# A change to a kernel

A Trainium2 kernel in Tile. Each change is traced through the code before it is run; then its result is given, and at the end why.

## The kernel

This version passes the check below.

~~~python
from contextlib import ExitStack
import concourse.bass as bass
import concourse.tile as tile
from concourse import mybir
from concourse.bass import ts
from concourse.masks import make_identity
from concourse._compat import with_exitstack
F32 = mybir.dt.float32
AF = mybir.ActivationFunctionType
ALU = mybir.AluOpType
AX = mybir.AxisListType
P = 128
N_HEADS = 16
TOP_K = 2
LN_EPS = 1e-5
DIV_EPS = 1e-8
@with_exitstack
def layer_kernel(
    ctx: ExitStack,
    tc: tile.TileContext,
    x: bass.AP,
    wqT: bass.AP,
    wkT: bass.AP,
    wvT: bass.AP,
    woT: bass.AP,
    bq: bass.AP,
    bk: bass.AP,
    bv: bass.AP,
    w_router: bass.AP,
    ebias: bass.AP,
    w_gate: bass.AP,
    w_up: bass.AP,
    w_down: bass.AP,
    a_gate: bass.AP,
    b_gate: bass.AP,
    a_up: bass.AP,
    b_up: bass.AP,
    a_down: bass.AP,
    b_down: bass.AP,
    out: bass.AP,
):
    nc = tc.nc
    PSUM = bass.MemoryType.PSUM
    DRAM = bass.MemoryType.DRAM
    EN = mybir.EngineType
    ctx.enter_context(tc.manual_schedule(engines={EN.PE, EN.DVE, EN.Activation, EN.Pool}))
    NT, D = x.shape
    DFF = w_gate.shape[1]
    E = w_router.shape[1]
    LR = a_gate.shape[1]
    RANK = LR // (E + 1)
    ER = E * RANK
    SCALE = 1.0 / RANK
    DK = D // N_HEADS
    HPC = P // DK
    NC = D // P
    NTILE = NT // P
    TB = 512
    TPB = TB // P
    NBATCH = 2
    TPBATCH = NTILE // NBATCH
    BT = NT // NBATCH
    FULL = DFF // P
    NP = FULL // 2
    REST = DFF - FULL * P
    RC = slice(FULL * P, DFF)
    SG = P // 32
    HD = D // 2
    UT = TB // 2
    NQ = UT // P
    NPQ = NC // 2
    def by_chunk(w):
        return w.rearrange("(c p) n -> p c n", p=P)
    def pool(stack, name, bufs=1, **k):
        return stack.enter_context(tc.tile_pool(name=name, bufs=bufs, reuse_waits="tile", **k))
    const = pool(ctx, "const")
    dram = ctx.enter_context(tc.tile_pool(name="dram", bufs=1, space=DRAM))
    slots = pool(ctx, "slots")
    def slot(k, shape, name):
        return slots.tile([P, *shape], F32, tag=f"s{k}", name=name)
    h_dram = [[dram.tile([2, P, 4, UT], F32, name=f"h_dram{b}_{j}") for j in range(NP)] for b in range(NBATCH)]
    r_dram = [dram.tile([2, REST, 2, UT], F32, name=f"r_dram{b}") for b in range(NBATCH)]
    q_dram = [[dram.tile([2, P, 4, UT], F32, name=f"q_dram{b}_{j}") for j in range(NPQ)] for b in range(NBATCH)]
    kvo_dram = [dram.tile([P, NC, D], F32, name=f"kvo_dram{b}") for b in range(NBATCH)]
    ffn_stack = ExitStack()
    ffn = pool(ffn_stack, "ffn")
    xnT = [[slot(2 * b + i, [2, BT], f"xnT{b}_{i}") for i in range(2)] for b in range(NBATCH)]
    def xt(b, c, cols):
        return xnT[b][c // 2][:, c % 2, cols]
    p2_stack = ExitStack()
    p2 = pool(p2_stack, "p2")
    p2w = pool(p2_stack, "p2w", bufs=2)
    p1_stack = ExitStack()
    p1 = pool(p1_stack, "p1", side="right")
    p1w = pool(p1_stack, "p1w", bufs=2, side="right")
    ident = const.tile([P, P], F32, name="ident")
    make_identity(nc, ident)
    x_sb = {}
    x_ring = slot(9, [4, D], "x_ring")
    def load_x(i):
        x_sb[i] = x_ring[:, i % 4, :]
        nc.sync.dma_start(out=x_sb[i], in_=x[ts(i, P), :])
    wk_sb = p1.tile([P, NC, D + E], F32, name="wk_sb")
    load_x(0)
    load_x(1)
    nc.scalar.dma_start(out=wk_sb[:, :, D:], in_=by_chunk(w_router))
    bk_sb = p1.tile([P, D], F32, name="bk_sb")
    nc.scalar.dma_start(out=bk_sb, in_=bk.partition_broadcast(P))
    for c in range(NC):
        nc.sync.dma_start(out=wk_sb[:, c, 0:D], in_=wkT[ts(c, P), :])
    load_x(2)
    load_x(3)
    a_in = p1.tile([P, NC, 2, LR], F32, name="a_in")
    for i, a in enumerate((a_gate, a_up)):
        nc.sync.dma_start(out=a_in[:, :, i, :], in_=by_chunk(a))
    ad_sb = const.tile([P, FULL + 1, LR], F32, name="ad_sb")
    nc.sync.dma_start(out=ad_sb[:, 0:FULL, :], in_=by_chunk(a_down[0 : FULL * P, :]))
    nc.sync.dma_start(out=ad_sb[0:REST, FULL, :], in_=a_down[RC, :])
    eb_sb = p2.tile([P, E], F32, name="eb_sb")
    nc.sync.dma_start(out=eb_sb, in_=ebias.partition_broadcast(P))
    bv_sb = p1.tile([P, NC], F32, name="bv_sb")
    with nc.allow_non_contiguous_dma("one column for each chunk"):
        nc.sync.dma_start(out=bv_sb, in_=bv.rearrange("(c p) -> p c", p=P))
    bq_sb = p2.tile([P, NC], F32, name="bq_sb")
    nc.sync.dma_start(out=bq_sb, in_=bq)
    n_sa = 2 * NC + FULL + 1
    n_sat = (n_sa + SG - 1) // SG
    sat = const.tile([P, n_sat, P], F32, name="sat")
    sa = p2.tile([P, n_sat * SG, 32], F32, name="sa")
    ones = p1.tile([P, P], F32, name="ones")
    nc.gpsimd.memset(ones, 1.0)
    ksd = []
    for b in range(NBATCH):
        t = p2.tile([P, 2, NC, 32], F32, name=f"ksd{b}")
        nc.gpsimd.memset(t, 0.0)
        ksd.append(t)
    nc.gpsimd.memset(sa, 0.0)
    agu_sb = p2.tile([P, NC, 2 * ER], F32, name="agu_sb")
    def gather_factors():
        for i in range(2):
            nc.gpsimd.tensor_copy(sa[:, i * NC : (i + 1) * NC, 0:RANK], a_in[:, :, i, ER:LR])
            nc.gpsimd.tensor_copy(agu_sb[:, :, i * ER : (i + 1) * ER], a_in[:, :, i, 0:ER])
        nc.gpsimd.tensor_copy(sa[:, 2 * NC : 2 * NC + FULL, 0:RANK], ad_sb[:, 0:FULL, ER:LR])
        nc.gpsimd.tensor_copy(sa[0:REST, 2 * NC + FULL, 0:RANK], ad_sb[0:REST, FULL, ER:LR])
    before = p2.tile([P, E, E], F32, name="before")
    nc.gpsimd.memset(before, 0.0)
    for e in range(1, E):
        nc.gpsimd.memset(before[:, e, 0:e], 1.0)
    spread = p2.tile([P, 2, P], F32, name="spread")
    def make_spread():
        for c in range(SG):
            rows = slice(c * 32, (c + 1) * 32)
            for g in range(2):
                nc.gpsimd.tensor_copy(
                    spread[rows, g, :].rearrange("p (h k) -> p h k", k=DK),
                    ident[rows, :]
                    .rearrange("p (c h j) -> p c h j", h=HPC, j=32 // HPC)[:, c, :, 4 * g : 4 * g + 1]
                    .to_broadcast([32, HPC, DK]),
                )
    mv = p1.tile([P, NTILE, nc.vector.BN_AGGR_DIM], F32, name="mv")
    rstd = p1.tile([P, NTILE], F32, name="rstd")
    wT = [const.tile([P, BT], F32, name=f"wT{b}") for b in range(NBATCH)]
    psum1 = ExitStack()
    ps_kv_pool = pool(psum1, "ps_kv", space=PSUM)
    ps_pool = [pool(psum1, "ps1", bufs=4, space=PSUM)]
    def bank(name, shape=None):
        return ps_pool[0].tile(shape or [P, TB], F32, tag="ps", name=name)
    def stats(first, n):
        for i in range(first, first + n):
            st = p1w.tile([P, nc.vector.BN_STATS_DIM], F32, tag="st", name=f"st{i}")
            nc.vector.bn_stats(out=st, in_=x_sb[i])
            nc.vector.bn_aggr(out=mv[:, i, :], in_=st)
        sl = slice(first, first + n)
        ve = p1w.tile([P, TPB], F32, tag="ve", name=f"ve{first}")[:, 0:n]
        nc.vector.tensor_scalar_add(ve, mv[:, sl, 1], LN_EPS)
        sd = p1w.tile([P, TPB], F32, tag="sd", name=f"sd{first}")[:, 0:n]
        nc.scalar.activation(sd, ve, AF.Sqrt)
        r0 = p1w.tile([P, TPB], F32, tag="r0", name=f"r0{first}")[:, 0:n]
        nc.vector.reciprocal(r0, sd)
        nt = p1w.tile([P, TPB], F32, tag="nt", name=f"nt{first}")[:, 0:n]
        nc.vector.tensor_mul(nt, r0, r0)
        nc.vector.tensor_mul(nt, nt, ve)
        nc.vector.tensor_scalar(nt, nt, -0.5, 1.5, ALU.mult, ALU.add)
        nc.vector.tensor_mul(rstd[:, sl], r0, nt)
    xns = {}
    def norm(i):
        xns[i] = p1w.tile([P, D], F32, tag="xn", name=f"xn{i}", bufs=4)
        nc.vector.tensor_scalar(
            xns[i], x_sb[i], mv[:, i, 0:1], rstd[:, i : i + 1], ALU.subtract, ALU.mult
        )
    def transpose_x(i):
        pt = bank(f"pt{i}", [P, NC, P])
        for c in range(NC):
            nc.tensor.transpose(pt[:, c, :], xns[i][:, ts(c, P)], ident)
        for k in range(2):
            nc.scalar.copy(xnT[i // TPBATCH][k][:, :, ts(i % TPBATCH, P)], pt[:, 2 * k : 2 * k + 2, :])
    lg = {}
    def project_k(i):
        cols = ts(i % TPBATCH, P)
        pk = [bank(f"pk{i}_{s}", [P, HD + s * E]) for s in range(2)]
        for c in range(NC):
            for s in range(2):
                nc.tensor.matmul(
                    pk[s], xt(i // TPBATCH, c, cols), wk_sb[:, c, s * HD : (s + 1) * HD + s * E],
                    start=(c == 0), stop=(c == NC - 1),
                )
        g, t = i // TPB, i % TPB
        if t == 0:
            lg[g] = p2.tile([P, TPB, E], F32, tag="lg", name=f"lg{g}", bufs=2)
        nc.scalar.copy(lg[g][:, t, :], pk[1][:, HD:])
        kt = p1w.tile([P, D], F32, tag="kt", name=f"kt{i}")
        for s in range(2):
            nc.vector.tensor_add(kt[:, ts(s, HD)], pk[s][:, 0:HD], bk_sb[:, ts(s, HD)])
        ek = p1w.tile([P, D], F32, tag="ek", name=f"ek{i}")
        nc.vector.tensor_scalar_min(ek, kt, 0.0)
        nc.scalar.activation(ek, ek, AF.Exp)
        return kt, ek
    def elu_k(kt, ek):
        nc.vector.scalar_tensor_tensor(kt, kt, 0.0, ek, ALU.max, ALU.add)
    def accumulate(i, pg, ksum, xn, kt):
        j = i % TPBATCH
        if j == 0:
            nc.gpsimd.tensor_copy(ksum, kt)
        else:
            nc.gpsimd.tensor_add(ksum, ksum, kt)
        for m in range(NC):
            nc.tensor.matmul(pg[m], xn[:, ts(m, P)], kt, start=(j == 0), stop=(j == TPBATCH - 1))
    class Finish:
        def __init__(self, b, pg, ksum):
            self.b, self.pg, self.ksum = b, pg, ksum
        def copies(self):
            self.gt = slot(7, [NC, D], f"gt{self.b}")
            for m in range(NC):
                nc.scalar.copy(self.gt[:, m, :], self.pg[m])
        def sums(self):
            pr = bank(f"pr{self.b}")
            nc.tensor.matmul(pr, ones, self.ksum, start=True, stop=True)
            self.ksr = p1.tile([P, D], F32, tag="ksr", name=f"ksr{self.b}")
            nc.scalar.copy(self.ksr, pr)
            pc = bank(f"pc{self.b}", [P, NC])
            for c in range(NC):
                nc.tensor.matmul(pc[:, c : c + 1], self.ksum[:, ts(c, P)], ones[:, 0:1], start=True, stop=True)
            for h in range(HPC):
                rows = slice(h * DK, (h + 1) * DK)
                for g in range(2):
                    nc.vector.tensor_copy(
                        ksd[self.b][rows, g, :, 8 * h + 4 * g : 8 * h + 4 * g + 4],
                        pc[rows, :].unsqueeze(2).to_broadcast([DK, NC, 4]),
                    )
        def values(self):
            self.kvd = p1.tile([P, NC, P], F32, tag="kvd", name=f"kvd{self.b}")
            nc.gpsimd.memset(self.kvd, 0.0)
            pv = bank(f"pv{self.b}", [P, NC, P])
            for c in range(NC):
                for m in range(NC):
                    nc.tensor.matmul(
                        pv[:, c, :], wv_sb[:, m, ts(c, P)], self.gt[:, m, ts(c, P)], start=(m == 0), stop=(m == NC - 1)
                    )
            for c in range(NC):
                for h in range(HPC):
                    rows = slice(h * DK, (h + 1) * DK)
                    at = slice(c * P + h * DK, c * P + (h + 1) * DK)
                    nc.vector.scalar_tensor_tensor(
                        self.kvd[rows, c, rows], self.ksr[rows, at], bv_sb[rows, c : c + 1], pv[rows, c, rows],
                        ALU.mult, ALU.add,
                    )
        def outputs(self):
            for c in range(NC):
                po = bank(f"pko{self.b}_{c}")
                nc.tensor.matmul(po, self.kvd[:, c, :], wo_sb[:, c, :], start=True, stop=True)
                nc.scalar.copy(self.gt[:, c, :], po)
            nc.sync.dma_start(out=kvo_dram[self.b], in_=self.gt)
    def shared_factors(i):
        pa = bank(f"psa{i}")
        nc.tensor.matmul(
            pa[:, 0:P], sa[:, i * SG : (i + 1) * SG, :].rearrange("p s r -> p (s r)"), ident, start=True, stop=True
        )
        nc.scalar.mul(sat[:, i, :], pa[:, 0:P], SCALE)
    def route(n):
        sc = p2.tile([P, TPB, E], F32, tag="sc", name=f"sc{n}")
        nc.scalar.activation(sc, lg[n], AF.Sigmoid)
        bi = p2.tile([P, TPB, E], F32, tag="bi", name=f"bi{n}")
        nc.vector.tensor_add(bi, sc, eb_sb.unsqueeze(1).to_broadcast([P, TPB, E]))
        sh = [P, TPB, E, E]
        bj = bi.unsqueeze(2).to_broadcast(sh)
        be = bi.unsqueeze(3).to_broadcast(sh)
        gt = p2.tile(sh, F32, tag="gt", name=f"gt{n}")
        nc.vector.tensor_tensor(gt, bj, be, ALU.is_gt)
        eq = p2.tile(sh, F32, tag="eq", name=f"eq{n}")
        nc.vector.tensor_tensor(eq, bj, be, ALU.is_equal)
        nc.vector.tensor_mul(eq, eq, before.unsqueeze(1).to_broadcast(sh))
        nc.vector.tensor_add(gt, gt, eq)
        rank = p2.tile([P, TPB, E], F32, tag="rank", name=f"rank{n}")
        nc.vector.tensor_reduce(rank, gt, AX.X, ALU.add)
        ws = p2.tile([P, TPB, E], F32, tag="ws", name=f"ws{n}")
        nc.vector.scalar_tensor_tensor(ws, rank, TOP_K - 0.5, sc, ALU.is_lt, ALU.mult)
        sm = p2.tile([P, TPB], F32, tag="sm", name=f"sm{n}")
        nc.vector.tensor_reduce(sm, ws, AX.X, ALU.add)
        nc.vector.tensor_scalar_add(sm, sm, DIV_EPS)
        nc.vector.reciprocal(sm, sm)
        nc.vector.tensor_scalar_mul(sm, sm, SCALE)
        nc.vector.tensor_mul(ws, ws, sm.unsqueeze(2).to_broadcast([P, TPB, E]))
        wx = p2.tile([P, TPB, 2, ER], F32, tag="wx", name=f"wx{n}")
        for t in range(TPB):
            nc.gpsimd.tensor_copy(
                wx[:, t, :, :].rearrange("p i (e r) -> p i e r", r=RANK),
                ws[:, t, :].unsqueeze(1).unsqueeze(3).to_broadcast([P, 2, E, RANK]),
            )
        return wx
    def weights_across(n, wx):
        pw = bank(f"pw{n}")
        for t in range(TPB):
            nc.tensor.transpose(pw[:, ts(t, P)], wx[:, t, :, :].rearrange("p i r -> p (i r)"), ident)
        nc.scalar.copy(wT[n // 2][:, ts(n % 2, TB)], pw)
    tsum = []
    def token_sums(b):
        b11, b12 = xnT[b][0][:, :, 0:TB], xnT[b][0][:, :, TB:BT]
        b21, b22 = xnT[b][1][:, :, 0:TB], xnT[b][1][:, :, TB:BT]
        ts_ = {1: b11, 2: b21, 3: b22}
        tsum.append(ts_)
        t12 = slot(10 if b == 0 else 9, [2, 2, TB], f"t12_{b}")
        ts_[5], ts_[6] = t12[:, 0], t12[:, 1]
        nc.gpsimd.tensor_sub(ts_[5], b12, b11)
        yield
        nc.gpsimd.tensor_sub(ts_[6], b22, ts_[5])
        yield
        t34 = slot(11, [2, 2, TB], "t34_0") if b == 0 else tsp.tile([P, 2, 2, TB], F32, tag="t2", name="t34_1")
        ts_[7], ts_[4] = t34[:, 0], t34[:, 1]
        nc.gpsimd.tensor_sub(ts_[7], b22, b12)
        yield
        nc.gpsimd.tensor_sub(ts_[4], b21, ts_[6])
        yield
    wqs = []
    def query_weight_sums():
        t = slot(8, [4, 2, HD], "wq_sums")
        a = wq_sb.rearrange("p (k2 k) (m2 m) -> p k2 k m2 m", k=2, m=HD)
        a11, a12, a21, a22 = (a[:, k2, :, m2, :] for m2 in range(2) for k2 in range(2))
        nc.gpsimd.tensor_add(t[:, 0], a21, a22)
        nc.gpsimd.tensor_sub(t[:, 1], t[:, 0], a11)
        nc.gpsimd.tensor_sub(t[:, 2], a11, a21)
        nc.gpsimd.tensor_sub(t[:, 3], a12, t[:, 1])
        wqs.extend((None, a11, a12, t[:, 3], a22, t[:, 0], t[:, 1], t[:, 2]))
    stats(0, 1)
    norm(0)
    stats(1, 1)
    norm(1)
    load_x(4)
    load_x(5)
    transpose_x(0)
    stats(2, 2)
    sums0, sums1 = token_sums(0), token_sums(1)
    late = None
    fin = []
    wx = {}
    for i in range(NTILE):
        if i == 0:
            wv_sb = slot(4, [NC, D], "wv_sb")
            nc.sync.dma_start(out=wv_sb, in_=by_chunk(wvT))
        if i == 1:
            wo_sb = slot(5, [NC, D], "wo_sb")
            nc.sync.dma_start(out=wo_sb, in_=by_chunk(woT))
        if i == 2:
            wq_sb = slot(6, [NC, D], "wq_sb")
            nc.sync.dma_start(out=wq_sb, in_=by_chunk(wqT))
        if i + 1 < NTILE:
            transpose_x(i + 1)
        if i + 2 < NTILE:
            norm(i + 2)
        if i + 6 < NTILE:
            load_x(i + 6)
        kt, ek = project_k(i)
        if i % 2 == 1 and i + 3 < NTILE:
            stats(i + 3, 2)
        n = i // TPB - 1
        if i % TPB == 0 and n >= 0:
            wx[n] = route(n)
        elu_k(kt, ek)
        if i % TPB == 2 and n >= 0:
            weights_across(n, wx[n])
        if i % TPBATCH == 3 and fin:
            fin[0].outputs()
        if i == 1:
            gather_factors()
            make_spread()
        if 3 <= i < 3 + n_sat:
            shared_factors(i - 3)
        if i == 4:
            query_weight_sums()
        if late is not None:
            accumulate(*late)
            if i % TPBATCH == 0:
                fin.append(Finish(i // TPBATCH - 1, late[1], late[2]))
                fin[0].copies()
            if i % TPBATCH == 1 and fin:
                fin[0].sums()
                fin[0].values()
        if i % TPBATCH == 0:
            pg = [ps_kv_pool.tile([P, D], F32, tag=f"pg{m}", name=f"pg{i}_{m}") for m in range(NC)]
            ksum = p1.tile([P, D], F32, tag="ksum", name=f"ksum{i}")
        late = (i, pg, ksum, xns.pop(i), kt)
        if TPBATCH + 2 <= i < TPBATCH + 6:
            next(sums0)
    bgu_sb = ffn.tile([2 * ER, DFF], F32, name="bgu_sb")
    for i, w in enumerate((b_gate, b_up)):
        nc.sync.dma_start(out=bgu_sb[i * ER : (i + 1) * ER, :], in_=w[0:ER, :])
    xa = [ffn.tile([P, BT], F32, name=f"xa{b}") for b in range(NBATCH)]
    bdiff = ffn.tile([2 * ER, NP * P], F32, name="bdiff")
    qt = {}
    def query_unit(b, c, hooks):
        if b == 0:
            q = {(k, g): p2w.tile([P, TB], F32, tag=f"qt{k}{g}", name=f"qt{k}{g}", bufs=1)
                 for k in (c, c + NPQ) for g in range(2)}
        else:
            t = slot(4 + c, [4, TB], f"qt1_{c}")
            q = {(k, g): t[:, 2 * i + g, :] for i, k in enumerate((c, c + NPQ)) for g in range(2)}
        qt.update({(b, k, g): v for (k, g), v in q.items()})
        c11, c12, c21, c22 = (q[k, g] for k in (c, c + NPQ) for g in range(2))
        def product(p):
            pq = bank(f"pq{p}_{b}_{c}")
            for k in range(2):
                nc.tensor.matmul(
                    pq, wqs[p][:, k, ts(c, P)], tsum[b][p][:, k, :], start=(k == 0), stop=(k == 1)
                )
            return pq
        def elu(k, g):
            v = q[k, g]
            eq = p2w.tile([P, TB], F32, tag="tmp", name=f"eq{b}_{k}_{g}", bufs=3)
            nc.vector.tensor_scalar(eq, v, bq_sb[:, k : k + 1], 0.0, ALU.add, ALU.min)
            nc.scalar.activation(v, v, AF.Relu, bias=bq_sb[:, k : k + 1])
            nc.scalar.activation(eq, eq, AF.Exp)
            later(lambda: nc.gpsimd.tensor_add(v, v, eq))
        def hook(name):
            for f in hooks.get(name, ()):
                f()
        nc.scalar.copy(c21, product(1))
        nc.vector.tensor_add(c11, c21, product(2))
        elu(c, 0)
        hook("P2")
        nc.vector.tensor_add(c21, c21, product(6))
        flush()
        hook("P6")
        nc.vector.tensor_add(c12, c21, product(5))
        hook("P5")
        p7 = product(7)
        nc.vector.tensor_add(c22, c12, p7)
        nc.vector.tensor_add(c21, c21, p7)
        elu(c + NPQ, 1)
        hook("P7")
        nc.vector.tensor_add(c12, c12, product(3))
        flush()
        elu(c, 1)
        hook("P3")
        nc.vector.tensor_add(c21, c21, product(4))
        flush()
        elu(c + NPQ, 0)
        hook("P4")
        flush()
    pending = []
    def later(f):
        pending.append(f)
    def flush():
        while pending:
            pending.pop(0)()
    def low_rank_in(n):
        b, g = divmod(n, 2)
        cols = ts(g, TB)
        pa = bank(f"pxa{n}")
        for c in range(NC):
            nc.tensor.matmul(pa, agu_sb[:, c, :], xt(b, c, cols), start=(c == 0), stop=(c == NC - 1))
        nc.vector.tensor_mul(xa[b][:, cols], pa, wT[b][:, cols])
    dens = {}
    def denominators(b):
        pd = bank(f"pd{b}")
        for g in range(2):
            for c in range(NC):
                nc.tensor.matmul(
                    pd[c * 32 : (c + 1) * 32, :], ksd[b][:, g, c, :], qt[b, c, g], start=(g == 0), stop=(g == 1)
                )
        den = p2w.tile([P, TB], F32, tag="den", name=f"den{b}", bufs=1)
        nc.vector.tensor_scalar_add(den, pd, DIV_EPS)
        nc.vector.reciprocal(den, den)
        dens[b] = den
    def attend(b, g):
        pb = []
        for c in range(NC):
            rows = slice(c * 32, (c + 1) * 32)
            pb.append(bank(f"pb{b}_{g}_{c}"))
            nc.tensor.matmul(pb[c], spread[rows, g, :], dens[b][rows, :], start=True, stop=True)
        for c in range(NC):
            v = qt[b, c, g]
            nc.vector.tensor_mul(v, v, pb[c])
            j, i = c % NPQ, c // NPQ
            nc.sync.dma_start(
                out=q_dram[b][j][:, :, 2 * i + g, :].rearrange("s p n -> p s n"),
                in_=v.rearrange("p (s n) -> p s n", n=UT),
            )
    A11, A12, A21, A22, S1, S2, S3, S4 = range(8)
    A_OF = {1: A11, 2: A12, 3: S4, 4: A22, 5: S1, 6: S2, 7: S3}
    wsum = {}
    def load_weights(j):
        ws = []
        for i, w in enumerate((w_gate, w_up)):
            if j % 2 and i == 0:
                t = slot(8, [8, 2 * P], f"w{i}_{j}")
            elif j % 2:
                t = tsp.tile([P, 8, 2 * P], F32, tag="t3", name=f"w{i}_{j}")
            else:
                t = tsp.tile([P, 8, 2 * P], F32, tag=f"t{i}", name=f"w{i}_{j}")
            v = t.rearrange("p s (k m) -> p s k m", m=P)
            for half in range(2):
                f = (j + half * NP) * P
                nc.sync.dma_start(
                    out=v[:, 2 * half : 2 * half + 2, :, :].rearrange("p s k m -> p (s k) m"),
                    in_=by_chunk(w)[:, :, f : f + P],
                )
            ws.append(t)
        sb = ffn.tile([P, 2, 2, P], F32, tag="sb", name=f"sb{j}", bufs=2)
        for i, w in enumerate((b_gate, b_up)):
            for k in range(SG):
                nc.sync.dma_start(
                    out=sb[k * 32 : k * 32 + RANK, i, :, :],
                    in_=w[ER:LR, 0 : 2 * NP * P].rearrange("r (h n) -> r h n", h=2)[:, :, ts(j, P)],
                )
        wsum[j] = (ws, sb)
    def fold_pe(j, i):
        sb = wsum[j][1]
        pf = []
        for k in range(NC):
            rows = slice(k * 32, k * 32 + RANK)
            pf.append(bank(f"pf{i}_{j}_{k}"))
            nc.tensor.matmul(pf[k][:, 0 : 2 * P], sat[rows, i, :], sb[rows, i, :, :], start=True, stop=True)
        return pf
    def fold_dve(j, i, pf):
        t = wsum[j][0][i]
        v = t.rearrange("p s (k m) -> p s k m", m=P)
        for k in range(NC):
            at = v[:, k // 2 : k // 2 + 3 : 2, k % 2, :]
            nc.vector.tensor_add(at, at, pf[k][:, 0 : 2 * P].rearrange("p (h m) -> p h m", h=2))
        nc.vector.tensor_add(t[:, S1, :], t[:, A21, :], t[:, A22, :])
        nc.vector.tensor_sub(t[:, S3, :], t[:, A11, :], t[:, A21, :])
        nc.vector.tensor_sub(t[:, S2, :], t[:, S1, :], t[:, A11, :])
        nc.vector.tensor_sub(t[:, S4, :], t[:, A12, :], t[:, S2, :])
    wx[3] = route(3)
    def last_sums():
        accumulate(*late)
        fin.append(Finish(1, late[1], late[2]))
        fin[1].copies()
        psum1.close()
        ps_pool[0] = pool(ctx, "ps", bufs=8, space=PSUM)
    query_unit(0, 0, {
        "P2": [last_sums],
        "P5": [lambda: fin[1].sums(), lambda: next(sums1), lambda: next(sums1)],
        "P3": [lambda: weights_across(3, wx[3])],
    })
    query_unit(0, 1, {
        "P2": [lambda: fin[1].values()],
        "P7": [lambda: fin[1].outputs()],
    })
    p1_stack.close()
    tsp = pool(ctx, "tsp", side="right")
    load_weights(0)
    for _ in range(2):
        next(sums1)
    nc.gpsimd.tensor_sub(bdiff, bgu_sb[:, 0 : NP * P], bgu_sb[:, NP * P : 2 * NP * P])
    low_rank_in(0)
    denominators(0)
    low_rank_in(1)
    def fold(j, i):
        return lambda: fold_dve(j, i, fold_pe(j, i))
    query_unit(1, 0, {
        "P2": [lambda: attend(0, 0)],
        "P7": [lambda: attend(0, 1)],
    })
    query_unit(1, 1, {
        "P6": [fold(0, 0)],
        "P7": [fold(0, 1)],
    })
    load_weights(1)
    low_rank_in(2)
    denominators(1)
    low_rank_in(3)
    def u_tile(name):
        return up_.tile([P, TB], F32, tag="u", name=name)
    def gated(gate, up, m, tag, store):
        h = hp.tile([P, TB], F32, tag="h", name=f"h{tag}")
        nc.scalar.activation(h[0:m, :], gate[0:m, :], AF.Sigmoid)
        def rest():
            nc.vector.tensor_mul(h[0:m, :], h[0:m, :], gate[0:m, :])
            nc.vector.tensor_mul(h[0:m, :], h[0:m, :], up[0:m, :])
            store(h)
        later(rest)
    def unit(j, b, hooks):
        ws = wsum[j][0]
        tag = f"{j}_{b}"
        f1, f2 = ts(j, P), ts(j + NP, P)
        blk = [ts(0, TB), ts(1, TB)]
        ps = {}
        c = {}
        def low_rank(terms):
            for p, w, cols, g in terms:
                for m in range(2):
                    ps[m, p] = bank(f"p{p}{m}_{tag}")
                    rows = slice(m * ER, (m + 1) * ER)
                    nc.tensor.matmul(ps[m, p], w[rows, cols], xa[b][rows, blk[g]], start=True, stop=False)
        def products(p):
            for m in range(2):
                first = (m, p) not in ps
                if first:
                    ps[m, p] = bank(f"p{p}{m}_{tag}")
                for k in range(2):
                    nc.tensor.matmul(
                        ps[m, p], ws[m][:, A_OF[p], ts(k, P)], tsum[b][p][:, k, :],
                        start=first and k == 0, stop=(k == 1),
                    )
            return ps[0, p], ps[1, p]
        def gate(half, g):
            def store(h):
                nc.sync.dma_start(
                    out=h_dram[b][j][:, :, 2 * half + g, :].rearrange("s p n -> p s n"),
                    in_=h.rearrange("p (s n) -> p s n", n=UT),
                )
            gated(c[0, half, g], c[1, half, g], P, f"{half}{g}_{tag}", store)
        def hook(name):
            for f in hooks.get(name, ()):
                f()
        low_rank([(2, bgu_sb, f1, 0), (5, bgu_sb, f2, 1)])
        u = [u_tile(f"u{m}_{tag}") for m in range(2)]
        u4 = [u_tile(f"v{m}_{tag}") for m in range(2)]
        pp = products(1)
        for m in range(2):
            nc.scalar.copy(u[m], pp[m])
        hook("P1")
        pp = products(2)
        for m in range(2):
            c[m, 0, 0] = u_tile(f"c11{m}_{tag}")
            nc.vector.tensor_add(c[m, 0, 0], u[m], pp[m])
        flush()
        gate(0, 0)
        pp = products(6)
        for m in range(2):
            nc.vector.tensor_add(u[m], u[m], pp[m])
        hook("P6")
        pp = products(5)
        for m in range(2):
            nc.vector.tensor_add(u4[m], u[m], pp[m])
        flush()
        hook("P5")
        pp = products(7)
        for m in range(2):
            c[m, 1, 1] = u_tile(f"c22{m}_{tag}")
            nc.vector.tensor_add(c[m, 1, 1], u4[m], pp[m])
            nc.vector.tensor_add(u[m], u[m], pp[m])
        gate(1, 1)
        hook("P7")
        low_rank([(3, bdiff, f1, 1), (4, bgu_sb, f2, 0)])
        pp = products(3)
        for m in range(2):
            nc.vector.tensor_add(u4[m], u4[m], pp[m])
            c[m, 0, 1] = u4[m]
        flush()
        gate(0, 1)
        pp = products(4)
        for m in range(2):
            nc.vector.tensor_add(u[m], u[m], pp[m])
            c[m, 1, 0] = u[m]
        flush()
        gate(1, 0)
    def rest_weights():
        t = p3.tile([P, 2, NC, REST], F32, name="w_rest")
        sb = p3.tile([P, 2, REST], F32, name="sb_rest")
        for i, (w, bw) in enumerate(((w_gate, b_gate), (w_up, b_up))):
            nc.sync.dma_start(out=t[:, i, :, :], in_=by_chunk(w)[:, :, RC])
            for k in range(SG):
                nc.sync.dma_start(out=sb[k * 32 : k * 32 + RANK, i, :], in_=bw[ER:LR, RC])
        return t, sb
    def fold_rest(i):
        t, sb = w_rest
        pf = []
        for k in range(NC):
            rows = slice(k * 32, k * 32 + RANK)
            pf.append(bank(f"pfr{i}_{k}"))
            nc.tensor.matmul(pf[k][:, 0:REST], sat[rows, i, :], sb[rows, i, :], start=True, stop=True)
        for k in range(NC):
            nc.vector.tensor_add(t[:, i, k, :], t[:, i, k, :], pf[k][:, 0:REST])
    def rest(b):
        ws = w_rest[0]
        ps = {}
        for g in range(2):
            for m in range(2):
                ps[m, g] = bank(f"pr{m}_{b}_{g}")
                rows = slice(m * ER, (m + 1) * ER)
                nc.tensor.matmul(ps[m, g][0:REST, :], bgu_sb[rows, RC], xa[b][rows, ts(g, TB)], start=True, stop=False)
        for g in range(2):
            for m in range(2):
                for k in range(NC):
                    nc.tensor.matmul(
                        ps[m, g][0:REST, :], ws[:, m, k, :], xt(b, k, ts(g, TB)), start=False, stop=(k == NC - 1)
                    )
            flush()
            def store(h, g=g):
                nc.sync.dma_start(
                    out=r_dram[b][:, :, g, :].rearrange("s p n -> p s n"),
                    in_=h[0:REST, :].rearrange("p (s n) -> p s n", n=UT),
                )
            gated(ps[0, g], ps[1, g], REST, f"r{b}_{g}", store)
    B_OF = {1: 0, 2: 2, 3: 3, 4: 7, 5: 4, 6: 5, 7: 6}
    def block_diffs(t):
        nc.gpsimd.tensor_sub(t[:, 4, :], t[:, 1, :], t[:, 0, :])
        nc.gpsimd.tensor_sub(t[:, 5, :], t[:, 3, :], t[:, 4, :])
        nc.gpsimd.tensor_sub(t[:, 6, :], t[:, 3, :], t[:, 1, :])
        nc.gpsimd.tensor_sub(t[:, 7, :], t[:, 2, :], t[:, 5, :])
    wd = []
    def load_down(j, k):
        t = slot(k, [8, 2 * P], f"wd{j}")
        for half in range(2):
            nc.sync.dma_start(
                out=t[:, 2 * half : 2 * half + 2, :].rearrange("p s n -> p (s n)"),
                in_=w_down[ts(j + half * NP, P), :],
            )
        wd.append(t)
    def fold_down(j, half):
        f = j + half * NP
        v = wd[j][:, 2 * half : 2 * half + 2, :].rearrange("p s n -> p (s n)")
        i = 2 * NC + f
        rows = slice(i % SG * 32, i % SG * 32 + RANK)
        pf = bank(f"pfd{f}")
        nc.tensor.matmul(pf, sat[rows, i // SG, :], sb_d[rows, :], start=True, stop=True)
        nc.vector.tensor_add(v, v, pf)
        if half == 1:
            block_diffs(wd[j])
    def load_kvo(b):
        ws = []
        for j in range(NPQ):
            if j == 0:
                t = tsp.tile([P, 8, 2 * P], F32, tag="t3", name=f"kvo{b}_0")
            else:
                t = slot(0, [8, 2 * P], f"kvo{b}_1")
            for half in range(2):
                nc.sync.dma_start(
                    out=t[:, 2 * half : 2 * half + 2, :].rearrange("p s n -> p (s n)"),
                    in_=kvo_dram[b][:, j + half * NPQ, :],
                )
            ws.append(t)
        return ws
    def load_last():
        sb = tsp.tile([P, D], F32, name="sb_d")
        for k in range(SG):
            nc.sync.dma_start(out=sb[k * 32 : k * 32 + RANK, :], in_=b_down[ER:LR, :])
        wdr = tsp.tile([REST + 1, D], F32, name="wdr")
        nc.sync.dma_start(out=wdr[0:REST, :], in_=w_down[RC, :])
        nc.sync.dma_start(out=wdr[REST : REST + 1, :], in_=b_down[LR : LR + 1, :])
        bd = tsp.tile([2 * ER, D], F32, name="bd_sb")
        for i in range(2):
            nc.sync.dma_start(out=bd[i * ER : (i + 1) * ER, :], in_=b_down[0:ER, :])
        return sb, wdr, bd
    def fold_down_rest():
        i = 2 * NC + FULL
        rows = slice(i % SG * 32, i % SG * 32 + RANK)
        pf = bank("pfdr")
        nc.tensor.matmul(pf[0:REST, :], sat[rows, i // SG, 0:REST], sb_d[rows, :], start=True, stop=True)
        nc.vector.tensor_add(wdr[0:REST, :], wdr[0:REST, :], pf[0:REST, :])
    sb_d, wdr, bd_sb = load_last()
    attend(1, 0)
    attend(1, 1)
    p2_stack.close()
    ph3 = ExitStack()
    up_ = pool(ph3, "u", bufs=11)
    hp = pool(ph3, "hp", bufs=4)
    p3 = pool(ph3, "p3")
    RING = ("s1", "s10", "s11", "t0", "t1", "s2", "s3", "s9", "t2")
    NF = NP + NPQ
    feats = {}
    def load_feature(u, i):
        at = RING[(NF * u + i) % len(RING)]
        t = (slots if at[0] == "s" else tsp).tile([P, 8, UT], F32, tag=at, name=f"f{u}_{i}")
        b, s = divmod(u, 2)
        nc.sync.dma_start(out=t[:, 0:4, :], in_=h_dram[b][i][s] if i < NP else q_dram[b][i - NP][s])
        feats[u, i] = t
    def feature_sums(u, i):
        t = feats[u, i]
        nc.vector.tensor_add(t[:, 4, :], t[:, 1, :], t[:, 3, :])
        nc.vector.tensor_sub(t[:, 6, :], t[:, 0, :], t[:, 1, :])
        nc.vector.tensor_sub(t[:, 5, :], t[:, 4, :], t[:, 0, :])
        nc.vector.tensor_sub(t[:, 7, :], t[:, 2, :], t[:, 5, :])
    for j in range(NP):
        if 0 < j < NP - 1:
            load_weights(j + 1)
        if j < NP - 1:
            load_down(j, 4 + j)
        else:
            load_down(j, 8)
        if j == 2:
            w_rest = rest_weights()
        for b in range(NBATCH):
            hooks = {"P5": [lambda j=j, b=b: fold_down(j, b)]}
            if j + 1 < NP:
                hooks["P5"].append(fold(j + 1, b))
            elif b == 0:
                hooks["P6"] = [lambda: fold_rest(0)]
                hooks["P5"].append(lambda: fold_rest(1))
            else:
                hooks["P6"] = [fold_down_rest]
            unit(j, b, hooks)
            if j == NP - 1:
                if b == 1:
                    for i in range(3):
                        feature_sums(0, i)
                    for i in range(3, 5):
                        load_feature(0, i)
                rest(b)
                if b == 0:
                    kvo = load_kvo(0)
                    for t in kvo:
                        block_diffs(t)
                    for i in range(3):
                        load_feature(0, i)
    flush()
    for i in range(3, 5):
        feature_sums(0, i)
    ph3.close()
    ffn_stack.close()
    for i in range(5, NF):
        load_feature(0, i)
        feature_sums(0, i)
    p4w = pool(ctx, "p4w", bufs=2)
    H_OF = {1: 0, 2: 2, 3: 7, 4: 3, 5: 4, 6: 5, 7: 6}
    ORDER = (1, 6, 7, 2, 5, 3, 4)
    d1, d2 = slice(0, HD), slice(HD, D)
    def load_unit(u):
        b, s = divmod(u, 2)
        hr = p4w.tile([REST + 1, 3, UT], F32, tag="hr", name=f"hr{u}")
        nc.gpsimd.memset(hr[REST : REST + 1, :, :], 1.0)
        nc.sync.dma_start(out=hr[0:REST, 0:2, :], in_=r_dram[b][s])
        nc.gpsimd.tensor_sub(hr[:, 2, :], hr[:, 0, :], hr[:, 1, :])
        xr = []
        for g in range(2):
            t = p4w.tile([P, NQ, D], F32, tag=f"xr{g}", name=f"xr{u}_{g}")
            first = b * BT + g * TB + s * UT
            nc.sync.dma_start(out=t, in_=x[first : first + UT, :].rearrange("(q p) d -> p q d", p=P))
            xr.append((t, first))
        return hr, xr
    def emit_unit(u, loaded, last):
        hr, xr = loaded
        b, s = divmod(u, 2)
        ps = {p: bank(f"po{p}_{u}", [P, NQ, HD]) for p in ORDER}
        def term(p, q, lhsT, rhs, start=False, stop=False):
            nc.tensor.matmul(ps[p][:, q, :], lhsT, rhs, start=start, stop=stop, skip_group_check=True)
        def products(n, w):
            f = feats[u, n]
            for p in ORDER:
                for q in range(NQ):
                    term(p, q, f[:, H_OF[p], ts(q, P)], w[:, B_OF[p], :],
                         start=(n == 0 and q == 0), stop=(n == NF - 1 and p in (1, 6, 7)))
        for n in range(NP):
            products(n, wd[n])
            if n == 1 and not last:
                for i in range(2):
                    load_feature(u + 1, i)
                    feature_sums(u + 1, i)
        ph = bank(f"ph{u}", [P, 2, UT])
        for j in range(NP):
            for half in range(2):
                nc.tensor.matmul(
                    ph[half * ER : (half + 1) * ER, :, :], ad_sb[:, j + half * NP, 0:ER],
                    feats[u, j][:, 2 * half : 2 * half + 2, :],
                    start=(j == 0), stop=(j == NP - 1 and half == 1), skip_group_check=True,
                )
        nc.tensor.matmul(
            ph[0:ER, :, :], ad_sb[0:REST, FULL, 0:ER], hr[0:REST, 0:2, :], start=False, stop=True, skip_group_check=True
        )
        had = p4w.tile([P, 3, UT], F32, tag="had", name=f"had{u}")
        nc.vector.tensor_mul(had[:, 0:2, :], ph, wT[b].rearrange("p (g n) -> p g n", g=2)[:, :, ts(s, UT)])
        nc.vector.tensor_sub(had[:, 2, :], had[:, 0, :], had[:, 1, :])
        if not last:
            for i in range(2, NF):
                load_feature(u + 1, i)
        for i in range(NPQ):
            products(NP + i, kvo[i])
        if u == 1:
            kvo_next = load_kvo(1)
            for t in kvo_next:
                block_diffs(t)
            kvo[:] = kvo_next
        def tmp(name):
            return p4w.tile([P, NQ, HD], F32, tag=name, name=f"{name}_{u}")
        (x1, first1), (x2, first2) = xr
        a, u2, u3 = tmp("a"), tmp("u2"), tmp("u3")
        nc.scalar.copy(a, ps[1])
        nc.gpsimd.tensor_add(x1[:, :, d1], x1[:, :, d1], a)
        nc.vector.tensor_add(u2, a, ps[6])
        nc.gpsimd.tensor_add(x1[:, :, d2], x1[:, :, d2], u2)
        nc.vector.tensor_add(u3, u2, ps[7])
        nc.vector.tensor_add(x2[:, :, d2], x2[:, :, d2], u3)
        nc.vector.tensor_add(x2[:, :, d1], x2[:, :, d1], u3)
        for t, w, end in ((hr, wdr, False), (had, bd_sb, True)):
            for p, i, d in ((5, 1, d2), (2, 0, d1), (3, 2, d2), (4, 1, d1)):
                for q in range(NQ):
                    term(p, q, t[:, i, ts(q, P)], w[:, d], stop=end)
        for t, d, p in ((x2, d2, 5), (x1, d2, 5), (x1, d1, 2), (x1, d2, 3), (x2, d1, 4)):
            nc.vector.tensor_add(t[:, :, d], t[:, :, d], ps[p])
            if t is x1 and p == 5:
                continue
            first = first1 if t is x1 else first2
            nc.sync.dma_start(
                out=out[first : first + UT, d].rearrange("(q p) d -> p q d", p=P), in_=t[:, :, d]
            )
        if not last:
            for i in range(2, NF):
                feature_sums(u + 1, i)
    nxt = load_unit(0)
    for u in range(4):
        this = nxt
        if u < 3:
            nxt = load_unit(u + 1)
        emit_unit(u, this, last=(u == 3))
def _laid_out(inputs):
    import numpy as np
    a = {k: np.asarray(v) for k, v in inputs.items()}
    at = {k[len("L0_attn_"):]: v for k, v in a.items() if k.startswith("L0_attn_")}
    ff = {k[len("L0_ffn_"):]: v for k, v in a.items() if k.startswith("L0_ffn_")}
    d = at["x"].shape[-1]
    def side_by_side(A, sA):
        return np.concatenate([A.transpose(1, 0, 2).reshape(A.shape[1], -1), sA], axis=1)
    def stacked(B, *more):
        return np.concatenate([B.reshape(-1, B.shape[2]), *more], axis=0)
    return {
        "x": at["x"].reshape(-1, d),
        "wqT": at["wq"].T,
        "wkT": at["wk"].T,
        "wvT": at["wv"].T,
        "woT": at["wo"].T,
        "bq": at["bq"].reshape(-1, P).T,
        "bk": at["bk"],
        "bv": at["bv"],
        "w_router": ff["W_router"],
        "ebias": ff["expert_bias"],
        "w_gate": ff["W_gate"],
        "w_up": ff["W_up"],
        "w_down": ff["W_down"],
        "a_gate": side_by_side(ff["A_gate"], ff["sA_gate"]),
        "b_gate": stacked(ff["B_gate"], ff["sB_gate"]),
        "a_up": side_by_side(ff["A_up"], ff["sA_up"]),
        "b_up": stacked(ff["B_up"], ff["sB_up"]),
        "a_down": side_by_side(ff["A_down"], ff["sA_down"]),
        "b_down": stacked(ff["B_down"], ff["sB_down"], at["bo"].reshape(1, -1)),
    }
def kernel(**inputs):
    import numpy as np
    import concourse.bacc as bacc
    from concourse.bass_utils import run_bass_kernel_spmd
    shape = np.asarray(inputs["L0_attn_x"]).shape
    nc = bacc.Bacc("TRN2", target_bir_lowering=False, num_devices=1)
    arrays, args = {}, []
    for name, a in _laid_out(inputs).items():
        a = np.ascontiguousarray(a)
        arrays[f"in_{name}_dram"] = a
        args.append(nc.dram_tensor(f"in_{name}_dram", a.shape, mybir.dt.from_np(a.dtype), kind="ExternalInput").ap())
    args.append(nc.dram_tensor("out_0_dram", (shape[0] * shape[1], shape[2]), F32, kind="ExternalOutput").ap())
    with tile.TileContext(nc) as tc:
        layer_kernel(tc, *args)
    r = run_bass_kernel_spmd(nc, [arrays], core_ids=[0])
    return r.results[0]["out_0_dram"].reshape(shape)
~~~

## The check

Each version is built for the chip and then run in the instruction-level simulator with its race detector on. The run must end, and the outputs must be finite and agree with the reference within bounds. A version can fail by a data race, a semaphore race, a deadlock, NaN or inf, wrong values, a read of memory that it has not written, or a refusal by the build. The simulator fills memory that was never written with NaN and refuses most reads of bytes that still belong to an earlier tile. Tile gives a tile its slot at its first write; tiles of one tag take their slots in the order in which the code first writes them, while other ready work may be reordered; a deadlock over slots is found when the kernel is built.

## Change 1, to the kernel above

~~~diff
--- before.py
+++ after.py
@@ -165,11 +165,12 @@
     ps_pool = [pool(psum1, "ps1", bufs=4, space=PSUM)]
     def bank(name, shape=None):
         return ps_pool[0].tile(shape or [P, TB], F32, tag="ps", name=name)
-    def stats(first, n):
+    def moments(first, n):
         for i in range(first, first + n):
             st = p1w.tile([P, nc.vector.BN_STATS_DIM], F32, tag="st", name=f"st{i}")
             nc.vector.bn_stats(out=st, in_=x_sb[i])
             nc.vector.bn_aggr(out=mv[:, i, :], in_=st)
+    def deviations(first, n):
         sl = slice(first, first + n)
         ve = p1w.tile([P, TPB], F32, tag="ve", name=f"ve{first}")[:, 0:n]
         nc.vector.tensor_scalar_add(ve, mv[:, sl, 1], LN_EPS)
@@ -335,20 +336,24 @@
         t = slot(8, [4, 2, HD], "wq_sums")
         a = wq_sb.rearrange("p (k2 k) (m2 m) -> p k2 k m2 m", k=2, m=HD)
         a11, a12, a21, a22 = (a[:, k2, :, m2, :] for m2 in range(2) for k2 in range(2))
+        wqs.extend((None, a11, a12, t[:, 3], a22, t[:, 0], t[:, 1], t[:, 2]))
         nc.gpsimd.tensor_add(t[:, 0], a21, a22)
+        yield
         nc.gpsimd.tensor_sub(t[:, 1], t[:, 0], a11)
+        yield
         nc.gpsimd.tensor_sub(t[:, 2], a11, a21)
+        yield
         nc.gpsimd.tensor_sub(t[:, 3], a12, t[:, 1])
-        wqs.extend((None, a11, a12, t[:, 3], a22, t[:, 0], t[:, 1], t[:, 2]))
-    stats(0, 1)
-    norm(0)
-    stats(1, 1)
-    norm(1)
-    load_x(4)
-    load_x(5)
+        yield
+    for i in range(2):
+        moments(i, 1)
+        deviations(i, 1)
+        norm(i)
+        load_x(i + 4)
     transpose_x(0)
-    stats(2, 2)
-    sums0, sums1 = token_sums(0), token_sums(1)
+    moments(2, 2)
+    deviations(2, 2)
+    wq_sums, sums0, sums1 = query_weight_sums(), token_sums(0), token_sums(1)
     late = None
     fin = []
     wx = {}
@@ -362,19 +367,24 @@
         if i == 2:
             wq_sb = slot(6, [NC, D], "wq_sb")
             nc.sync.dma_start(out=wq_sb, in_=by_chunk(wqT))
-        if i + 1 < NTILE:
+        if 0 < i < NTILE - 1:
             transpose_x(i + 1)
         if i + 2 < NTILE:
             norm(i + 2)
         if i + 6 < NTILE:
             load_x(i + 6)
         kt, ek = project_k(i)
-        if i % 2 == 1 and i + 3 < NTILE:
-            stats(i + 3, 2)
+        if i == 0:
+            transpose_x(1)
+        more = i % 2 == 1 and i + 3 < NTILE
+        if more:
+            moments(i + 3, 2)
+        elu_k(kt, ek)
+        if more:
+            deviations(i + 3, 2)
         n = i // TPB - 1
         if i % TPB == 0 and n >= 0:
             wx[n] = route(n)
-        elu_k(kt, ek)
         if i % TPB == 2 and n >= 0:
             weights_across(n, wx[n])
         if i % TPBATCH == 3 and fin:
@@ -384,8 +394,6 @@
             make_spread()
         if 3 <= i < 3 + n_sat:
             shared_factors(i - 3)
-        if i == 4:
-            query_weight_sums()
         if late is not None:
             accumulate(*late)
             if i % TPBATCH == 0:
@@ -398,6 +406,8 @@
             pg = [ps_kv_pool.tile([P, D], F32, tag=f"pg{m}", name=f"pg{i}_{m}") for m in range(NC)]
             ksum = p1.tile([P, D], F32, tag="ksum", name=f"ksum{i}")
         late = (i, pg, ksum, xns.pop(i), kt)
+        if 3 <= i < 7:
+            next(wq_sums)
         if TPBATCH + 2 <= i < TPBATCH + 6:
             next(sums0)
     bgu_sb = ffn.tile([2 * ER, DFF], F32, name="bgu_sb")
@@ -428,7 +438,8 @@
             nc.vector.tensor_scalar(eq, v, bq_sb[:, k : k + 1], 0.0, ALU.add, ALU.min)
             nc.scalar.activation(v, v, AF.Relu, bias=bq_sb[:, k : k + 1])
             nc.scalar.activation(eq, eq, AF.Exp)
-            later(lambda: nc.gpsimd.tensor_add(v, v, eq))
+            eng = nc.vector if c == NPQ - 1 and (k, g) in ((c, 1), (c + NPQ, 0)) else nc.gpsimd
+            later(lambda: eng.tensor_add(v, v, eq))
         def hook(name):
             for f in hooks.get(name, ()):
                 f()
@@ -545,11 +556,12 @@
         accumulate(*late)
         fin.append(Finish(1, late[1], late[2]))
         fin[1].copies()
+    def eight_banks():
         psum1.close()
         ps_pool[0] = pool(ctx, "ps", bufs=8, space=PSUM)
     query_unit(0, 0, {
         "P2": [last_sums],
-        "P5": [lambda: fin[1].sums(), lambda: next(sums1), lambda: next(sums1)],
+        "P5": [eight_banks, lambda: fin[1].sums(), lambda: next(sums1), lambda: next(sums1)],
         "P3": [lambda: weights_across(3, wx[3])],
     })
     query_unit(0, 1, {
@@ -752,14 +764,17 @@
         bd = tsp.tile([2 * ER, D], F32, name="bd_sb")
         for i in range(2):
             nc.sync.dma_start(out=bd[i * ER : (i + 1) * ER, :], in_=b_down[0:ER, :])
-        return sb, wdr, bd
+        diffs = [tsp.tile([w.shape[0], HD], F32, name=n) for w, n in ((wdr, "wdr_diff"), (bd, "bd_diff"))]
+        return sb, wdr, bd, *diffs
     def fold_down_rest():
         i = 2 * NC + FULL
         rows = slice(i % SG * 32, i % SG * 32 + RANK)
         pf = bank("pfdr")
         nc.tensor.matmul(pf[0:REST, :], sat[rows, i // SG, 0:REST], sb_d[rows, :], start=True, stop=True)
         nc.vector.tensor_add(wdr[0:REST, :], wdr[0:REST, :], pf[0:REST, :])
-    sb_d, wdr, bd_sb = load_last()
+        for t, w in ((wdr_diff, wdr), (bd_diff, bd_sb)):
+            nc.gpsimd.tensor_sub(t, w[:, 0:HD], w[:, HD:D])
+    sb_d, wdr, bd_sb, wdr_diff, bd_diff = load_last()
     attend(1, 0)
     attend(1, 1)
     p2_stack.close()
@@ -824,14 +839,13 @@
         feature_sums(0, i)
     p4w = pool(ctx, "p4w", bufs=2)
     H_OF = {1: 0, 2: 2, 3: 7, 4: 3, 5: 4, 6: 5, 7: 6}
-    ORDER = (1, 6, 7, 2, 5, 3, 4)
+    ORDER = (1, 6, 5, 2, 7, 3, 4)
     d1, d2 = slice(0, HD), slice(HD, D)
     def load_unit(u):
         b, s = divmod(u, 2)
-        hr = p4w.tile([REST + 1, 3, UT], F32, tag="hr", name=f"hr{u}")
+        hr = p4w.tile([REST + 1, 2, UT], F32, tag="hr", name=f"hr{u}")
         nc.gpsimd.memset(hr[REST : REST + 1, :, :], 1.0)
         nc.sync.dma_start(out=hr[0:REST, 0:2, :], in_=r_dram[b][s])
-        nc.gpsimd.tensor_sub(hr[:, 2, :], hr[:, 0, :], hr[:, 1, :])
         xr = []
         for g in range(2):
             t = p4w.tile([P, NQ, D], F32, tag=f"xr{g}", name=f"xr{u}_{g}")
@@ -850,27 +864,27 @@
             for p in ORDER:
                 for q in range(NQ):
                     term(p, q, f[:, H_OF[p], ts(q, P)], w[:, B_OF[p], :],
-                         start=(n == 0 and q == 0), stop=(n == NF - 1 and p in (1, 6, 7)))
+                         start=(n == 0 and q == 0), stop=(n == NF - 1 and p in (1, 6, 5)))
         for n in range(NP):
             products(n, wd[n])
             if n == 1 and not last:
                 for i in range(2):
                     load_feature(u + 1, i)
                     feature_sums(u + 1, i)
-        ph = bank(f"ph{u}", [P, 2, UT])
-        for j in range(NP):
-            for half in range(2):
+        ph = bank(f"ph{u}", [P, UT])
+        chunks = [(feats[u, j][:, 2 * half : 2 * half + 2, :], ad_sb[:, j + half * NP, 0:ER])
+                  for j in range(NP) for half in range(2)]
+        chunks.append((hr[0:REST], ad_sb[0:REST, FULL, 0:ER]))
+        for n, (f, a) in enumerate(chunks):
+            for g in range(2):
                 nc.tensor.matmul(
-                    ph[half * ER : (half + 1) * ER, :, :], ad_sb[:, j + half * NP, 0:ER],
-                    feats[u, j][:, 2 * half : 2 * half + 2, :],
-                    start=(j == 0), stop=(j == NP - 1 and half == 1), skip_group_check=True,
+                    ph[g * ER : (g + 1) * ER, :], a, f[:, g, :],
+                    start=(n == 0), stop=(n == len(chunks) - 1), skip_group_check=True,
                 )
-        nc.tensor.matmul(
-            ph[0:ER, :, :], ad_sb[0:REST, FULL, 0:ER], hr[0:REST, 0:2, :], start=False, stop=True, skip_group_check=True
-        )
-        had = p4w.tile([P, 3, UT], F32, tag="had", name=f"had{u}")
-        nc.vector.tensor_mul(had[:, 0:2, :], ph, wT[b].rearrange("p (g n) -> p g n", g=2)[:, :, ts(s, UT)])
-        nc.vector.tensor_sub(had[:, 2, :], had[:, 0, :], had[:, 1, :])
+        had = p4w.tile([P, UT], F32, tag="had", name=f"had{u}")
+        for g in range(2):
+            rows = slice(g * ER, (g + 1) * ER)
+            nc.vector.tensor_mul(had[rows, :], ph[rows, :], wT[b][rows, g * TB + s * UT : g * TB + (s + 1) * UT])
         if not last:
             for i in range(2, NF):
                 load_feature(u + 1, i)
@@ -884,21 +898,28 @@
         def tmp(name):
             return p4w.tile([P, NQ, HD], F32, tag=name, name=f"{name}_{u}")
         (x1, first1), (x2, first2) = xr
-        a, u2, u3 = tmp("a"), tmp("u2"), tmp("u3")
+        a, u2, u4 = tmp("a"), tmp("u2"), tmp("u4")
         nc.scalar.copy(a, ps[1])
         nc.gpsimd.tensor_add(x1[:, :, d1], x1[:, :, d1], a)
         nc.vector.tensor_add(u2, a, ps[6])
-        nc.gpsimd.tensor_add(x1[:, :, d2], x1[:, :, d2], u2)
-        nc.vector.tensor_add(u3, u2, ps[7])
-        nc.vector.tensor_add(x2[:, :, d2], x2[:, :, d2], u3)
-        nc.vector.tensor_add(x2[:, :, d1], x2[:, :, d1], u3)
-        for t, w, end in ((hr, wdr, False), (had, bd_sb, True)):
-            for p, i, d in ((5, 1, d2), (2, 0, d1), (3, 2, d2), (4, 1, d1)):
-                for q in range(NQ):
-                    term(p, q, t[:, i, ts(q, P)], w[:, d], stop=end)
-        for t, d, p in ((x2, d2, 5), (x1, d2, 5), (x1, d1, 2), (x1, d2, 3), (x2, d1, 4)):
+        nc.gpsimd.tensor_add(x2[:, :, d1], x2[:, :, d1], u2)
+        nc.vector.tensor_add(u4, u2, ps[5])
+        nc.vector.tensor_add(x1[:, :, d2], x1[:, :, d2], u4)
+        nc.vector.tensor_add(x2[:, :, d2], x2[:, :, d2], u4)
+        left = {2: (0, wdr[:, d1], bd_sb[:, d1]), 7: (1, wdr[:, d2], bd_sb[:, d2]),
+                3: (0, wdr[:, d2], bd_sb[:, d2]), 4: (1, wdr_diff, bd_diff)}
+        for p, (g, w, _) in left.items():
+            for q in range(NQ):
+                term(p, q, hr[:, g, ts(q, P)], w)
+        for pp in ((2, 7), (3, 4)):
+            for q in range(NQ):
+                for p in pp:
+                    g, _, w = left[p]
+                    rows = slice(g * ER, (g + 1) * ER)
+                    term(p, q, had[rows, ts(q, P)], w[rows, :], stop=True)
+        for t, d, p in ((x1, d1, 2), (x2, d2, 7), (x2, d1, 7), (x1, d2, 3), (x2, d1, 4)):
             nc.vector.tensor_add(t[:, :, d], t[:, :, d], ps[p])
-            if t is x1 and p == 5:
+            if p == 7 and d is d1:
                 continue
             first = first1 if t is x1 else first2
             nc.sync.dma_start(
~~~

### Trace

1. Hunks in order.
 - `stats` split into `moments`/`deviations`: tags st, ve, sd, r0, nt; `mv`, `rstd`.
 - `query_weight_sums` becomes a generator: s8, `wqs`.
 - Prologue loop: `load_x(4)`, `load_x(5)` come earlier on `x_ring`.
 - Main loop: `transpose_x(1)` after `project_k(0)`; `elu_k` earlier; `next(wq_sums)` at i=3..6.
 - `elu`: two of the adds move to VectorE.
 - `eight_banks` moves the close of psum1 from P2 to P5.
 - `load_last`: two new [.,HD] tiles in tsp; `fold_down_rest` fills them.
 - Last phase: ORDER, `hr` [.,2,UT], `ph` [P,UT], `had` [P,UT], a new output combination.

2. Sizes. `had` [P,..] contracts with `bd_sb` [2*ER,..], so ER=64. Slots s4..s7 and s8 hold wd0..wd4, so NP=5, FULL=10, NF=7. NC=4 and D=512 (four pg banks of [P,D]); BT=1024, NTILE=16, TPBATCH=8, HD=UT=256. E=8 and RANK=8 fit, with REST near 96.

3. Statistics. Is `rstd` ready for each `norm`? norm(0) and norm(1) follow their own deviations. norm(2) at i=0 and norm(3) at i=1 follow `deviations(2, 2)`. At i=1, moments(4,2) and deviations(4,2) run; norm(4) comes at i=2, norm(5) at i=3. The last pair is at i=11 (14, 15), normed at i=12, 13. x(i+4) was loaded at trip i-2, or in the prologue for tile 5. Closed.

4. `x_ring`. load_x(4) writes slot 0, whose readers moments(0) and norm(0) are already traced; load_x(5) writes slot 1 after norm(1). The dependency on the same bytes is tracked by access history. Later, load_x(i+6) writes slot (i+2)%4 right after norm(i+2).

5. Transposes: i=0 issues tile 1, i=1..14 issue tiles 2..15. project_k(1) comes in the next trip, so xnT columns of tile 1 exist. The four ps1 banks rotate: each pt has its two copies and each pk its copy and adds traced before the next borrower. xn has four buffers: norm(i+2) takes the slot of xn(i-2), whose last reader accumulate(i-2) was traced in trip i-1. kt has two buffers: kt(i) replaces kt(i-2), read by accumulate in trip i-1. `elu_k` earlier only follows its own `ek`. No cycle.

6. Generator. `wq_sb` is bound at i=2; the body first runs at i=3. Four `next` calls at i=3,4,5,6 execute t0, t1, t2, t3, each reading only earlier parts (t3 reads t1). `wqs` receives views early, but the first reader is `query_unit(0, 0)`, after the loop. The fourth call stops at the last yield, so no StopIteration. Written before read.

7. `eng`: for c=1 the keys (1,1) and (3,0) use VectorE, `v` and `eq` both SBUF at partition 0. The lambda captures its own call's `eng`. Pending work is flushed by the end of the unit, before denominators and attend.

8. `eight_banks`. Products 6 and 5 now still use ps1's four banks. Are any psum1 tiles used after the close? pq6 is read by the c21 add and pq5 by the c12 add, both before the P5 hook; pg is read in `copies()` at P2. The hook's first entry switches the pool before `sums()`. Later banks come from the new pool, waiting on earlier releases. Closed.

9. SBUF while p2, p2w and tsp are open, the tightest place for the two new tiles, in bytes per partition:
 const 512+3168+2560+8192 = 14432; slots 12*8192 = 98304; ffn about 5504+8192+2560+4096 = 20352; p2 about 12896; p2w 16384+6144+2048 = 24576; tsp 4*8192 + 3*2048 + 2*1024 = 40960. Sum 211520.
 The Trainium skill's SBUF page gives about 208 KiB usable, 212992. About 1.5 KB remains, narrow but inside. Phase 3: 14432+98304+20352+40960+22528+8192+3840 = 208608. The last phase is smaller, and `hr` and `had` shrink.

10. New diffs. `wdr_diff` [REST+1,HD] and `bd_diff` [128,HD] are written in `fold_down_rest` after the VectorE add to `wdr`, by GpSimd from SBUF only. That runs at j=4, b=1, hook P6, long before `emit_unit(0)`. Row REST of `wdr` is DMA-loaded, so the bias row is differenced too.

11. `ph`. Chunks: ten of K=128 plus `hr[0:REST]`. `feats[...][:, 2*half:2*half+2]` is (half, g=0..1), so f[:, g] is a token block and `ad_sb[:, j+half*NP]` the matching rows. Outputs go to partitions 0..63 and 64..127. Does the second start wipe the first group? n=0 starts once per g; the PSUM page limits clearing to the quadrants written: 0,1 and 2,3. The groups are disjoint, and both stop at n=10.

12. `had`. Rows g*64.. are multiplied by `wT[b][rows, g*512+s*256 ...]`. `wx` repeats the weights for both i, so rows 64..127 carry the same weights. Every row and column of `had` is written. One PSUM operand per instruction; partitions agree.

13. Algebra. P1..P7 come from H_OF/B_OF with T4 = B21-T2. New code: x1,d1 = P1+P2. x2,d1 gets u2 = P1+P6, then P7 and P4: C21. u4 = u2+P5; x1,d2 = u4+P3; x2,d2 = u4+P7. All four match the Winograd form.
 Corrections: P2 gets L(g0,d1), P3 L(g0,d2), P7 L(g1,d2). P7 also enters x2,d1, where P4 adds L(g1, d1-d2), giving L(g1,d1). Each bias appears once per block through the ones row of `hr`. Signs hold.

14. Flags. p in (1,6,5) stops at n=6, exactly the three banks read without corrections. The others get hr terms, then had with stop for each q. Only q=0 of n=0 starts a bank; q=1 overwrites because its bits are clear. Seven po banks plus ph are eight, first written in ORDER.

15. Row tiles. had terms use K=64 at rows 0 and 64, which may run concurrently. The PSUM page forbids different row tiles in one bank at the same time. The stream is 2,7,2,7 then 3,4,3,4: g=0 writes only banks 2 and 3, g=1 only 7 and 4. The preceding hr terms have K=REST+1, above 64, so they occupy rows of both halves; the last is bank 4, followed by bank 2. `lhsT` and `rhs` share their row start.

16. Tail. `p == 7 and d is d1` skips one store; x1,d1, x2,d2, x1,d2 and x2,d1 are each stored once, after their last add. ps[7] is read twice before its bank is reused. `hr[:,2]` has no remaining reader. GpSimd touches only SBUF: `a`, `u2`, x1, x2.

17. Weighing: no fault found. The riskiest new accesses are the half-row had terms, closed by `left`, which gives each product one `g`, so that no bank takes both row halves. The remaining doubt is the narrow SBUF total in step 9. Forecast: the version passes.

Verdict before the run: it passes the check (chance of passing: 87 in 100).

### Result

The version passed the check. It also gave the right result on a Trainium2 chip.

## Why change 1 passed

A near version failed with a data race:

~~~text
PsumBankConflict: PSUM bank conflict (core 0): PE WRITE(po2_0_2949) and the earlier PE WRITE(po2_0_2949) both use PSUM bank 2, partitions 0-31, and nothing orders them: the earlier instruction is PE instruction #1012 and engine PE is only synchronized with PE instructions through #982. PSUM collision: two Tensor Engine matmuls from different row tiles (stationary operands at SBUF partitions 64 and 0, tiling mode 64x128) write the same PSUM bank quadrant (partitions 0-127 and 0-127) without ordering. The PE array runs different row tiles of one tiling mode concurrently; on trn2 this is NRT error 1004 (PSUM_COLLISION) at 4 or more fp32 columns per matmul and silently wrong sums at 1-2 columns. [cut]
~~~

From that version to this one (the hunks that bear on the fault; 4 others are left out):

~~~diff
--- before.py
+++ after.py
@@ -870,22 +872,18 @@
                     load_feature(u + 1, i)
                     feature_sums(u + 1, i)
-        ph = bank(f"ph{u}", [P, 2, P])
+        ph = bank(f"ph{u}", [P, UT])
         chunks = [(feats[u, j][:, 2 * half : 2 * half + 2, :], ad_sb[:, j + half * NP, 0:ER])
                   for j in range(NP) for half in range(2)]
-        chunks.append((hr[0:REST, 0:2, :], ad_sb[0:REST, FULL, 0:ER]))
+        chunks.append((hr[0:REST], ad_sb[0:REST, FULL, 0:ER]))
         for n, (f, a) in enumerate(chunks):
-            for q in range(NQ):
+            for g in range(2):
                 nc.tensor.matmul(
-                    ph[q * ER : (q + 1) * ER, :, :], a, f[:, :, ts(q, P)],
+                    ph[g * ER : (g + 1) * ER, :], a, f[:, g, :],
                     start=(n == 0), stop=(n == len(chunks) - 1), skip_group_check=True,
                 )
-        had = p4w.tile([P, 3, P], F32, tag="had", name=f"had{u}")
-        for q in range(NQ):
-            rows = slice(q * ER, (q + 1) * ER)
-            nc.vector.tensor_mul(
-                had[rows, 0:2, :], ph[rows, :, :],
-                wT[b].rearrange("p (g n) -> p g n", g=2)[rows, :, s * UT + q * P : s * UT + (q + 1) * P],
-            )
-        nc.vector.tensor_sub(had[:, 2, :], had[:, 0, :], had[:, 1, :])
+        had = p4w.tile([P, UT], F32, tag="had", name=f"had{u}")
+        for g in range(2):
+            rows = slice(g * ER, (g + 1) * ER)
+            nc.vector.tensor_mul(had[rows, :], ph[rows, :], wT[b][rows, g * TB + s * UT : g * TB + (s + 1) * UT])
         if not last:
             for i in range(2, NF):
@@ -901,27 +899,26 @@
             return p4w.tile([P, NQ, HD], F32, tag=name, name=f"{name}_{u}")
         (x1, first1), (x2, first2) = xr
-        a, u2, u3 = tmp("a"), tmp("u2"), tmp("u3")
+        a, u2, u4 = tmp("a"), tmp("u2"), tmp("u4")
         nc.scalar.copy(a, ps[1])
         nc.gpsimd.tensor_add(x1[:, :, d1], x1[:, :, d1], a)
         nc.vector.tensor_add(u2, a, ps[6])
-        nc.gpsimd.tensor_add(x1[:, :, d2], x1[:, :, d2], u2)
-        nc.vector.tensor_add(u3, u2, ps[7])
-        nc.vector.tensor_add(x2[:, :, d2], x2[:, :, d2], u3)
-        nc.vector.tensor_add(x2[:, :, d1], x2[:, :, d1], u3)
-        of = {5: (1, d2), 2: (0, d1), 3: (2, d2), 4: (1, d1)}
-        def low_rank(pairs):
-            for pq in pairs:
-                for q, p in enumerate(pq):
-                    i, d = of[p]
-                    rows = slice(q * ER, (q + 1) * ER)
-                    term(p, q, had[rows, i, :], bd_sb[rows, d])
-        low_rank(((5, 2), (3, 4)))
-        for p, (i, d) in of.items():
+        nc.gpsimd.tensor_add(x2[:, :, d1], x2[:, :, d1], u2)
+        nc.vector.tensor_add(u4, u2, ps[5])
+        nc.vector.tensor_add(x1[:, :, d2], x1[:, :, d2], u4)
+        nc.vector.tensor_add(x2[:, :, d2], x2[:, :, d2], u4)
+        left = {2: (0, wdr[:, d1], bd_sb[:, d1]), 7: (1, wdr[:, d2], bd_sb[:, d2]),
+                3: (0, wdr[:, d2], bd_sb[:, d2]), 4: (1, wdr_diff, bd_diff)}
+        for p, (g, w, _) in left.items():
             for q in range(NQ):
-                term(p, q, hr[:, i, ts(q, P)], wdr[:, d])
-        low_rank(((2, 5), (4, 3)))
-        for t, d, p in ((x2, d2, 5), (x1, d2, 5), (x1, d1, 2), (x1, d2, 3), (x2, d1, 4)):
+                term(p, q, hr[:, g, ts(q, P)], w)
+        for pp in ((2, 7), (3, 4)):
+            for q in range(NQ):
+                for p in pp:
+                    g, _, w = left[p]
+                    rows = slice(g * ER, (g + 1) * ER)
+                    term(p, q, had[rows, ts(q, P)], w[rows, :], stop=True)
+        for t, d, p in ((x1, d1, 2), (x2, d2, 7), (x2, d1, 7), (x1, d2, 3), (x2, d1, 4)):
             nc.vector.tensor_add(t[:, :, d], t[:, :, d], ps[p])
-            if t is x1 and p == 5:
+            if p == 7 and d is d1:
                 continue
             first = first1 if t is x1 else first2
~~~

The easiest place to break is the low-rank tail on `had`. These matmuls use 64 stationary rows, starting at partition 0 or 64. The rule, in the PSUM page and repeated by the message: two row tiles of one tiling mode must not write one bank quadrant unordered.

The passing code keys the half to the token block `g`: `rows = slice(g * ER, (g + 1) * ER)`. `left` gives each product one `g`, so banks 2 and 3 take only rows 0-63, banks 7 and 4 only rows 64-127. P4 needs one half because `bd_diff` supplies d1 minus d2 as a weight.

The near version keyed the half to `q`: `rows = slice(q * ER, (q + 1) * ER)`. Every product has both q, so every corrected bank took both halves. `low_rank(((5, 2), (3, 4)))` wrote `po2` from partition 64, and `low_rank(((2, 5), (4, 3)))` wrote it from partition 0. The message names that bank, partitions 64 and 0, and mode 64x128; that these two matmuls are its pair is likely, not named. The `hr` matmuls between did not count as ordering. In the original kernel `had` was contracted over all its 128 rows, so its matmuls were not row tiles. The message predicts error 1004 for the near version; no run of it on a chip is shown.

The trace in hindsight. Step 15 decided it: it followed the row half of each `had` matmul to its bank and found "g=0 writes only banks 2 and 3, g=1 only 7 and 4". One item of step 1 is false: only `load_x(4)` comes earlier, while `load_x(5)` still follows `norm(1)`, as step 4 has it. Recounted: 211520 bytes in step 9, 11 chunks in step 11, seven po banks plus ph in step 14.

Steps 2 and 9 rest on guessed shapes (E, RANK and REST are not printed), as does step 15's "above 64" for the `hr` terms. The pass settles that the SBUF total fits. The accepted `hr`-then-`had` writes to banks 7 and 4 agree with that `hr` height, without printing it.

To carry over. When a matmul operand is split into partition halves to run as concurrent row tiles, list for each PSUM bank which row starts write it. Unless something orders the halves, key the split so that each bank gets one.
